# Expert input transpose moved from a transposing DMA to TensorE, with new staging, PSUM bank split and semaphores

A Trainium2 kernel in raw Bass, reviewed for correctness before it was run.

## The reference

~~~python
import numpy as np
import jax
import jax.numpy as jnp
def _softmax(x, axis=-1):
    return jax.nn.softmax(x, axis=axis)
def _gelu(x):
    return jax.nn.gelu(x, approximate=True)
def _silu(x):
    return jax.nn.silu(x)
def _sigmoid(x):
    return jax.nn.sigmoid(x)
def _layernorm(x, axis=-1, eps=1e-05):
    m = jnp.mean(x, axis=axis, keepdims=True)
    v = jnp.var(x, axis=axis, keepdims=True)
    return (x - m) / jnp.sqrt(v + eps)
def _scatter_add(tgt, idx, src, axis=0):
    return tgt.at[idx].add(src)
def _segment_sum(src, seg, n):
    return jax.ops.segment_sum(src, seg, n)
kernel_name = 'mk_lm_tower_d1_tok_ids1024_r4_ae537c'
def setup_inputs(seed: int=0):
    np.random.seed(seed)
    _w = jnp.asarray
    def _rec_inputs():
        import jax
        import jax.numpy as jnp
        _rk = jax.random.key(seed)
        x = jax.random.randint(jax.random.fold_in(_rk, 1), (2, 2048), 0, 64, jnp.int32)
        return x
    x = _rec_inputs()
    def _L0_tok_setup():
        import jax, jax.numpy as jnp
        import numpy as np
        N_FFT = 64
        HOP = 64
        NUM_FREQ = N_FFT // 2 + 1
        def _stft_mag(sig, window):
            L = sig.shape[1]
            pad = N_FFT // 2
            x = jnp.pad(sig, ((0, 0), (pad, pad)), mode='reflect')
            n_frames = 1 + L // HOP
            idx = jnp.arange(n_frames)[:, None] * HOP + jnp.arange(N_FFT)[None, :]
            frames = x[:, idx] * window
            spec = jnp.fft.rfft(frames, axis=-1)
            r, im = (spec.real, spec.imag)
            m2 = r * r + im * im
            mag = jnp.where(m2 == 0, 0.0, jnp.sqrt(jnp.where(m2 == 0, 1.0, m2)))
            return (mag, n_frames)
        def _linear_interp_last(feat, out_len):
            in_len = feat.shape[-1]
            coord = jnp.clip((jnp.arange(out_len) + 0.5) * (in_len / out_len) - 0.5, 0.0, in_len - 1.0)
            i0 = jnp.floor(coord).astype(jnp.int32)
            i1 = jnp.minimum(i0 + 1, in_len - 1)
            w = (coord - i0).astype(feat.dtype)
            return feat[..., i0] * (1.0 - w) + feat[..., i1] * w
        key = jax.random.key(seed)
        k0, k1, k2 = jax.random.split(key, 3)
        B, L, V, d_model = (2, 256, 64, 256)
        d_emb = int(d_model * 0.7)
        d_stft = d_model - d_emb
        input_ids = jax.random.randint(k0, (B, L), 0, V)
        emb_table = jax.random.normal(k1, (V, d_emb), jnp.float32) * 0.02
        proj_w = jax.random.normal(k2, (d_stft, V * NUM_FREQ), jnp.float32) * 0.02
        proj_b = jnp.zeros((d_stft,), jnp.float32)
        n = jnp.arange(N_FFT, dtype=jnp.float32)
        window = 0.5 * (1.0 - jnp.cos(2.0 * jnp.pi * n / N_FFT))
        return {'input_ids': input_ids, 'emb_table': emb_table, 'proj_w': proj_w, 'proj_b': proj_b, 'window': window}
    _L0_tok_all = _L0_tok_setup()
    _L0_tok_in = {k: v for k, v in _L0_tok_all.items() if k in ('emb_table', 'proj_w', 'proj_b', 'window')}
    del _L0_tok_all
    def _L0_attn_setup():
        import jax, jax.numpy as jnp
        import numpy as np
        H = 256
        W_CTX = 2
        def _local_attention(x, Wq, bq, Wk, bk, Wv, bv):
            B, S, Hd = x.shape
            Q = x @ Wq + bq
            K = x @ Wk + bk
            V = x @ Wv + bv
            w = W_CTX
            win = 2 * w + 1
            idx = jnp.arange(S)[:, None] + jnp.arange(-w, w + 1)[None, :]
            valid = (idx >= 0) & (idx < S)
            idx_c = jnp.clip(idx, 0, S - 1)
            Kw = K[:, idx_c]
            Vw = V[:, idx_c]
            scores = jnp.einsum('bsh,bswh->bsw', Q, Kw) / jnp.sqrt(jnp.float32(Hd))
            scores = jnp.where(valid[None], scores, -jnp.inf)
            probs = jax.nn.softmax(scores, axis=-1)
            return jnp.einsum('bsw,bswh->bsh', probs, Vw)
        key = jax.random.key(seed)
        ks = jax.random.split(key, 7)
        B, S = (4, 512)
        sd = 1.0 / np.sqrt(H)
        inp = {'sequence_output': jax.random.normal(ks[0], (B, S, H), dtype=jnp.float32), 'Wq': jax.random.uniform(ks[1], (H, H), jnp.float32, -sd, sd), 'bq': jax.random.uniform(ks[2], (H,), jnp.float32, -sd, sd), 'Wk': jax.random.uniform(ks[3], (H, H), jnp.float32, -sd, sd), 'bk': jax.random.uniform(ks[4], (H,), jnp.float32, -sd, sd), 'Wv': jax.random.uniform(ks[5], (H, H), jnp.float32, -sd, sd), 'bv': jax.random.uniform(ks[6], (H,), jnp.float32, -sd, sd)}
        return inp
    _L0_attn_all = _L0_attn_setup()
    _L0_attn_in = {k: v for k, v in _L0_attn_all.items() if k in ('Wq', 'bq', 'Wk', 'bk', 'Wv', 'bv')}
    del _L0_attn_all
    def _L0_ffn_setup():
        import math
        import jax, jax.numpy as jnp
        import numpy as np
        E = 8
        K = 2
        CF = 1.25
        D = 256
        F = 512
        B, S = (4, 512)
        key = jax.random.key(seed)
        ks = jax.random.split(key, 8)
        sd = 1.0 / math.sqrt(D)
        sf = 1.0 / math.sqrt(F)
        return {'x': jax.random.normal(ks[0], (B, S, D), jnp.float32), 'router_w': jax.random.normal(ks[1], (D, E), jnp.float32) * sd, 'router_b': jnp.zeros((E,), jnp.float32), 'w1': jax.random.normal(ks[2], (E, D, F), jnp.float32) * sd, 'b1': jax.random.normal(ks[3], (E, F), jnp.float32) * 0.01, 'w2': jax.random.normal(ks[4], (E, F, D), jnp.float32) * sf, 'b2': jax.random.normal(ks[5], (E, D), jnp.float32) * 0.01}
    _L0_ffn_all = _L0_ffn_setup()
    _L0_ffn_in = {k: v for k, v in _L0_ffn_all.items() if k in ('router_w', 'router_b', 'w1', 'b1', 'w2', 'b2')}
    del _L0_ffn_all
    return {'x': x, 'L0_tok_emb_table': _L0_tok_in['emb_table'], 'L0_tok_proj_w': _L0_tok_in['proj_w'], 'L0_tok_proj_b': _L0_tok_in['proj_b'], 'L0_tok_window': _L0_tok_in['window'], 'L0_attn_Wq': _L0_attn_in['Wq'], 'L0_attn_bq': _L0_attn_in['bq'], 'L0_attn_Wk': _L0_attn_in['Wk'], 'L0_attn_bk': _L0_attn_in['bk'], 'L0_attn_Wv': _L0_attn_in['Wv'], 'L0_attn_bv': _L0_attn_in['bv'], 'L0_ffn_router_w': _L0_ffn_in['router_w'], 'L0_ffn_router_b': _L0_ffn_in['router_b'], 'L0_ffn_w1': _L0_ffn_in['w1'], 'L0_ffn_b1': _L0_ffn_in['b1'], 'L0_ffn_w2': _L0_ffn_in['w2'], 'L0_ffn_b2': _L0_ffn_in['b2']}
def reference(x, L0_tok_emb_table, L0_tok_proj_w, L0_tok_proj_b, L0_tok_window, L0_attn_Wq, L0_attn_bq, L0_attn_Wk, L0_attn_bk, L0_attn_Wv, L0_attn_bv, L0_ffn_router_w, L0_ffn_router_b, L0_ffn_w1, L0_ffn_b1, L0_ffn_w2, L0_ffn_b2):
    import jax
    import jax.numpy as jnp
    def _L0_tok_ref(input_ids, emb_table, proj_w, proj_b, window):
        import jax, jax.numpy as jnp
        import numpy as np
        N_FFT = 64
        HOP = 64
        NUM_FREQ = N_FFT // 2 + 1
        def _stft_mag(sig, window):
            L = sig.shape[1]
            pad = N_FFT // 2
            x = jnp.pad(sig, ((0, 0), (pad, pad)), mode='reflect')
            n_frames = 1 + L // HOP
            idx = jnp.arange(n_frames)[:, None] * HOP + jnp.arange(N_FFT)[None, :]
            frames = x[:, idx] * window
            spec = jnp.fft.rfft(frames, axis=-1)
            r, im = (spec.real, spec.imag)
            m2 = r * r + im * im
            mag = jnp.where(m2 == 0, 0.0, jnp.sqrt(jnp.where(m2 == 0, 1.0, m2)))
            return (mag, n_frames)
        def _linear_interp_last(feat, out_len):
            in_len = feat.shape[-1]
            coord = jnp.clip((jnp.arange(out_len) + 0.5) * (in_len / out_len) - 0.5, 0.0, in_len - 1.0)
            i0 = jnp.floor(coord).astype(jnp.int32)
            i1 = jnp.minimum(i0 + 1, in_len - 1)
            w = (coord - i0).astype(feat.dtype)
            return feat[..., i0] * (1.0 - w) + feat[..., i1] * w
        B, L = input_ids.shape
        V = emb_table.shape[0]
        word_embeds = emb_table[input_ids]
        sig = jax.nn.one_hot(input_ids, V, dtype=jnp.float32)
        sig = jnp.transpose(sig, (0, 2, 1)).reshape(B * V, L)
        mag, T = _stft_mag(sig, window)
        feat = mag.reshape(B, V, T, NUM_FREQ).transpose(0, 3, 1, 2)
        feat = feat.reshape(B, NUM_FREQ * V, T)
        up = _linear_interp_last(feat, L)
        stft_feat = jnp.transpose(up, (0, 2, 1))
        stft_enc = stft_feat @ proj_w.T + proj_b
        return jnp.concatenate([word_embeds, stft_enc], axis=-1)
    def _L0_attn_ref(sequence_output, Wq, bq, Wk, bk, Wv, bv):
        import jax, jax.numpy as jnp
        import numpy as np
        H = 256
        W_CTX = 2
        def _local_attention(x, Wq, bq, Wk, bk, Wv, bv):
            B, S, Hd = x.shape
            Q = x @ Wq + bq
            K = x @ Wk + bk
            V = x @ Wv + bv
            w = W_CTX
            win = 2 * w + 1
            idx = jnp.arange(S)[:, None] + jnp.arange(-w, w + 1)[None, :]
            valid = (idx >= 0) & (idx < S)
            idx_c = jnp.clip(idx, 0, S - 1)
            Kw = K[:, idx_c]
            Vw = V[:, idx_c]
            scores = jnp.einsum('bsh,bswh->bsw', Q, Kw) / jnp.sqrt(jnp.float32(Hd))
            scores = jnp.where(valid[None], scores, -jnp.inf)
            probs = jax.nn.softmax(scores, axis=-1)
            return jnp.einsum('bsw,bswh->bsh', probs, Vw)
        return _local_attention(sequence_output, Wq, bq, Wk, bk, Wv, bv)
    def _L0_ffn_ref(x, router_w, router_b, w1, b1, w2, b2):
        import math
        import jax, jax.numpy as jnp
        import numpy as np
        E = 8
        K = 2
        CF = 1.25
        D = 256
        F = 512
        B, S = (4, 512)
        b, s, d = x.shape
        xf = x.reshape(-1, d)
        T = b * s
        A = T * K
        cap = max(1, int(math.ceil(CF * A / E)))
        logits = xf @ router_w + router_b
        probs = jax.nn.softmax(logits, axis=-1)
        topk_p, topk_i = jax.lax.top_k(probs, K)
        topk_p = topk_p / jnp.clip(topk_p.sum(-1, keepdims=True), 1e-09)
        a_tok = jnp.repeat(jnp.arange(T), K)
        a_exp = topk_i.reshape(-1)
        a_w = topk_p.reshape(-1)
        order = jnp.argsort(a_exp)
        se, st, sw = (a_exp[order], a_tok[order], a_w[order])
        counts = jnp.bincount(se, length=E)
        starts = jnp.cumsum(counts) - counts
        rank = jnp.arange(A) - starts[se]
        keep = rank < cap
        slot = jnp.where(keep, se * cap + rank, E * cap)
        buf = jnp.zeros((E * cap + 1, d), x.dtype).at[slot].set(xf[st])
        buf = buf[:-1].reshape(E, cap, d)
        h = jax.nn.gelu(jnp.einsum('ecd,edf->ecf', buf, w1) + b1[:, None, :], approximate=False)
        eo = jnp.einsum('ecf,efd->ecd', h, w2) + b2[:, None, :]
        eo_flat = jnp.concatenate([eo.reshape(E * cap, d), jnp.zeros((1, d), x.dtype)], axis=0)
        w = jnp.where(keep, sw, 0.0)[:, None]
        out = jnp.zeros_like(xf).at[st].add(eo_flat[slot] * w)
        return out.reshape(b, s, d)
    h = _L0_tok_ref(x, L0_tok_emb_table, L0_tok_proj_w, L0_tok_proj_b, L0_tok_window)
    h = h + _L0_attn_ref(_layernorm(h, axis=-1), L0_attn_Wq, L0_attn_bq, L0_attn_Wk, L0_attn_bk, L0_attn_Wv, L0_attn_bv)
    h = h + _L0_ffn_ref(_layernorm(h, axis=-1), L0_ffn_router_w, L0_ffn_router_b, L0_ffn_w1, L0_ffn_b1, L0_ffn_w2, L0_ffn_b2)
    return h
_drawn_inputs = setup_inputs
def setup_inputs(seed=0):
    import zlib
    import numpy as np
    out = dict(_drawn_inputs(seed))
    spreads = {'L0_tok_proj_b': (0.0, 0.1), 'L0_ffn_router_b': (0.0, 0.1)}
    factors = {'L0_attn_Wq': 8.0,
     'L0_attn_bq': 38.272,
     'L0_attn_Wk': 8.0,
     'L0_attn_bk': 64.0,
     'L0_ffn_b1': 8.0,
     'L0_ffn_b2': 7.482}
    for name, (base, spread) in spreads.items():
        noise = np.random.default_rng([zlib.crc32(name.encode()), seed]).standard_normal(out[name].shape)
        drawn = base * np.exp(spread * noise) if base else spread * noise
        out[name] = jnp.asarray(drawn.astype(out[name].dtype))
    for name, factor in factors.items():
        out[name] = (out[name] * factor).astype(out[name].dtype)
    return out
~~~

## The kernel before

This version passed the check below.

Parts that the change does not touch are left out, as marked.

~~~python
from contextlib import ExitStack
import numpy as np
import concourse.bass as bass
from concourse import mybir
ALU = mybir.AluOpType
ACT = mybir.ActivationFunctionType
AX = mybir.AxisListType
F32 = mybir.dt.float32
F16 = mybir.dt.float16
BF16 = mybir.dt.bfloat16
I32 = mybir.dt.int32
P = 128
B, L = 2, 2048
TOK = B * L
V, NF, FR = 64, 33, 33
H, DE = 256, 179
DS = H - DE
NFP = 17
KZ = V + FR + 1
GRP, NG = 512, TOK // 512
NT = TOK // P
TPG = GRP // P
WCTX = 2
WIN = GRP + 2 * WCTX
KEYS = P + 2 * WCTX
EVEN = KZ - 2
HW = WIN // 2
OW = H + 8 + 1
E, FF = 8, 512
CAP = 1280
ST = CAP // P
HS = ST // 2
HALF = HS * P
CH = HALF // 2
FT = FF // P
STAGES = 10
EXTRA = 384
XB = 3
GB = 4
HALVES = 2 * E
RING = 16
ROW = H + 16
META = E + 1
FAR = 32768.0
CHUNKS = ((0, 2), (2, 2), (4, 2), (6, 1), (7, 1))
EPS = 1e-5
DFT_SCALE = 256.0
X_SCALE = 16.0
W_SCALE = 256.0
FRAMES_PER_BANK = 512 // (2 * NFP)
C_DFT = 0
C_IOTA = C_DFT + 4 * NFP
C_PART = C_IOTA + P
C_ID = C_PART + 1
C_TRI = C_ID + P
C_SUM = C_TRI + P
C_ROW97 = C_SUM + (NG // 2) ** 2
C_TOK = C_ROW97 + KZ
C_PREF = C_TOK + NT
C_BASE = C_PREF + E
C_LIM = C_BASE + E
C_DUMP = C_LIM + E
C_PAD = C_DUMP + 2 * NT
NCONST = C_PAD + ST
def wait(eng, sem, value):
    if isinstance(value, int) and value <= 0:
        return
    eng.wait_ge(sem, value)
def build(nc, ids_frames, ids_win, window, emb, proj_w, proj_b, wq, wk, wv, bqk, bv, wr, br,
          w1, b1, w2, b2, consts, frames_of, masks, out):
    with ExitStack() as ctx:
        def sb(name, shape, dt=F32):
            return ctx.enter_context(nc.sbuf_tensor(name, shape, dt))
        def sem(name):
            return ctx.enter_context(nc.semaphore(name))
        w1s = sb("w1s", [P, 2, E, 2, FF], F16)
        w2s = sb("w2s", [P, 2, E, FT, H], F16)
        b1s = sb("b1s", [P, E, FT])
        con = sb("con", [P, NCONST])
        slots = sb("slots", [P, 2, NT], I32)
        counts = sb("counts", [P, NT, E], BF16)
        before = sb("before", [P, E])
        before_b = sb("before_b", [P, E], BF16)
        base_b = sb("base_b", [P, E], BF16)
        meta = sb("meta", [P, HALVES, HS, META], I32)
        tri_b = sb("tri_b", [P, P], BF16)
        ones_b = sb("ones_b", [P, P], BF16)
        sixteen = sb("sixteen", [P, TPG])
        reg_h = sb("reg_h", [P, NT * OW])
        reg_z = sb("reg_z", [P, NG * WIN + RING * ROW])
        reg_w = sb("reg_w", [P, 2048])
        reg_a = sb("reg_a", [P, 8960])
        reg_p = sb("reg_p", [P, 2 * TPG * H])
        reg_r = sb("reg_r", [P, 896])
        def carve(region, at, parts, dims, dt=F32, first=0):
            size = {F32: 4, I32: 4, F16: 2, BF16: 2}[dt]
            n = int(np.prod(dims))
            words = (n * size + 3) // 4
            ap = region[first:first + parts, at:at + words]
            if dt != F32:
                ap = ap.bitcast(dt)
            if len(dims) > 1:
                names = [f"d{i}" for i in range(len(dims))]
                ap = ap.rearrange(f"p ({' '.join(names)}) -> p {' '.join(names)}",
                                  **{m: d for m, d in zip(names[1:], dims[1:])})
            return ap
        onehot = carve(reg_h, 0, P, [B * FR, V], F16)
        sq = carve(reg_h, 2112, P, [B * FR, 2, NFP])
        sq_floor = carve(reg_h, 2112, P, [B * FR * NFP])
        m2 = carve(reg_h, 4356, P, [B * FR, NFP])
        root = carve(reg_h, 5478, P, [B * FR, NFP])
        mag = carve(reg_h, 6600, P, [NFP, B * FR])
        pw = carve(reg_a, 0, P, [NFP, DS])
        hc = reg_h[:, :].rearrange("p (t c) -> p t c", c=OW)
        hT = carve(reg_h, 0, P, [2, 2, FT, HALF], F16)
        y = carve(reg_h, 5120, P, [2, HS, H])
        gel = carve(reg_a, 0, P, [GB, CH])
        assert 7680 <= NT * OW and 6600 + NFP * B * FR <= NT * OW
        zall = carve(reg_z, 0, KZ, [NG, WIN])
        ids = carve(reg_z, NG * WIN, V, [NG, WIN], I32)
        x2w = carve(reg_z, NG * WIN, P, [RING, ROW])
        x2i = carve(reg_z, NG * WIN, P, [RING, ROW], I32)
        x2 = carve(reg_z, NG * WIN, P, [RING, 2 * ROW], F16)
        xT = carve(reg_z, 0, P, [XB, 4, HALF], F16)
        metaf = meta[:, :, :, :].bitcast(F32)
        assert XB * 4 * HALF // 2 <= NG * WIN
        stage = [carve(reg_w, 2 * FF * n, P, [2 * FF]) if n < 2 else
                 carve(reg_h, 2 * FF * (n - 2), P, [2 * FF]) for n in range(STAGES)]
        stage += stage[:2 * E - STAGES]
        mask = carve(reg_a, 0, P, [4, TPG, KEYS])
        used = 4 * TPG * KEYS
        def work(parts, dims, dt=F32):
            nonlocal used
            ap = carve(reg_a, used, parts, dims, dt)
            used += (int(np.prod(dims)) * (2 if dt in (F16, BF16) else 4) + 3) // 4
            return ap
        u = work(KZ, [WIN])
        zq = work(KZ, [GRP])
        gT = work(KZ, [GRP])
        sm = work(P, [TPG, KEYS])
        pr = work(P, [TPG, KEYS])
        zm, zm_odd = (carve(reg_a, used - k * TPG * KEYS, KZ, [2, HW]) for k in (1, 2))
        prT = work(P, [GRP])
        prE = work(2 * WCTX, [TPG, 32])
        ut = work(P, [TPG + 1, KZ])
        yT = work(KZ, [GRP])
        inv_std = work(KZ, [2, WIN])
        sd = work(NG // 2, [2, HW])
        rinv = work(NG // 2, [2, HW])
# ... lines 150 to 154 left out
        warm = work(P, [2])
        assert used <= 8960
        qT, kT, tvT = (carve(reg_a, 4 * TPG * KEYS + k, P, [2, B, KZ]) for k in (
            WIN + GRP, WIN, WIN + 2 * GRP + 2 * TPG * KEYS))
        cut = 0
        def route(dims, dt=F32):
# ... lines 161 to 169 left out
        newly = route([E])
        assert cut <= 896
        stats = sb("stats", [P, NT, 6])
        gap, var2, half_v, seed = (sb(n, [P, NT]) for n in ("gap", "var2", "half_v", "seed"))
# ... lines 174 to 187 left out
        wd = carve(reg_h, 7788, P, [2, 2 * NFP])
        wd_hi = carve(reg_h, 7856, P, [2, 2 * NFP], F16)
        wd16 = carve(reg_h, 7890, P, [2, 2 * NFP], F16)
        bv_s = carve(reg_h, 8192, 1, [H])
        pbs = carve(reg_h, 8192, P, [DS])
# ... lines 193 to 196 left out
        bank = [ctx.enter_context(nc.psum_tensor(f"bank{i}", [P, 512], F32)) for i in range(8)]
        bank_s = [bank[0], bank[1]]
        ranks = bank[5][:, 0:8 * E]
        slot_rows = nc.dram_tensor("slot_rows", [E * CAP + 2 * TOK, ROW], F32, kind="Internal").ap()
        slot_x = slot_rows.bitcast(F16)
        inv_dram = nc.dram_tensor("inv_rows", [NG, WIN], F32, kind="Internal").ap()
        ld_con_first = sem("ld_con_first")
# ... lines 204 to 216 left out
            "v_done", "v_chain", "tb_centred", "b_done", "b_ready"))
        tvT_done, tvT_ready, lr_done, tabs_ready = (sem(n) for n in (
            "tvT_done", "tvT_ready", "lr_done", "tabs_ready"))
        z_ready, mz_done, zm_ready, zm_used, sd_ready, rinv_ready, inv_landed, one_landed = (sem(n) for n in (
            "z_ready", "mz_done", "zm_ready", "zm_used", "sd_ready", "rinv_ready", "inv_landed", "one_landed"))
        u_ready, g_done, g_ready, s_done, masked, max_ready, nmax_ready = (sem(n) for n in (
            "u_ready", "g_done", "g_ready", "s_done", "masked", "max_ready", "nmax_ready"))
        exp_done, rec_ready, probs_ready, ut_done, ut_ready, pt_done = (sem(n) for n in (
            "exp_done", "rec_ready", "probs_ready", "ut_done", "ut_ready", "pt_done"))
        prT_ready, mix_done, mix_ready, zq_ready, o_done, hc_ready = (sem(n) for n in (
            "prT_ready", "mix_done", "mix_ready", "zq_ready", "o_done", "hc_ready"))
        stats_ready = sem("stats_ready")
        hout_ready, scaled, pair_hi, stage_free = (sem(n) for n in (
            "hout_ready", "scaled", "pair_hi", "stage_free"))
        var_chain, r_ready, x_hi, x_lo, rows_sent, fill_ready, filled = (sem(n) for n in (
            "var_chain", "r_ready", "x_hi", "x_lo", "rows_sent", "fill_ready", "filled"))
        rt_chain, logits_ready, exps_ready, counts_ready, ranks_done, ranks_read, slots_ready = (sem(n) for n in (
            "rt_chain", "logits_ready", "exps_ready", "counts_ready", "ranks_done", "ranks_read", "slots_ready"))
        l1_done, gelu_done, hi_ready, lo_ready = (sem(n) for n in (
            "l1_done", "gelu_done", "hi_ready", "lo_ready"))
        y_done, y_scaled, y_ready, b2_ready, misc_ready = (sem(n) for n in (
            "y_done", "y_scaled", "y_ready", "b2_ready", "misc_ready"))
        sent_low = [sem(f"sent_low{c}") for c in range(len(CHUNKS))]
        sent_high = [sem(f"sent_high{c}") for c in range(len(CHUNKS))]
        landed = [sem(f"landed{j}") for j in range(XB)]
        hout_sent = [sem(f"hout_sent{j}") for j in range(2)]
        scattered = [sem(f"scattered{j}") for j in range(2)]
        iota_f = con[:, C_IOTA:C_IOTA + P]
        part_f = con[:, C_PART:C_PART + 1]
        ident = con[:, C_ID:C_ID + P]
        def chunk_tiles(c):
            first, n = CHUNKS[c]
            return range(TPG * first, TPG * (first + n))
        def ended(g):
            return [c for c, (first, n) in enumerate(CHUNKS) if first + n - 1 == g]
        def chunk_of(n):
            return next(c for c in range(len(CHUNKS)) if n in chunk_tiles(c))
        w1_v = w1.rearrange("e (k p) f -> p e k f", p=P)
# ... lines 255 to 263 left out
        def _(sp):
# ... lines 265 to 297 left out
            def spread_inverse(g):
                wait(sp, u_ready, 2 * (g - 1))
                wait(sp, inv_landed, 32 * g)
                src = inv_dram[g:g + 1, :]
                sp.dma_start(inv_std[0:EVEN, g % 2, :], src.partition_broadcast(EVEN)).then_inc(inv_landed, 16)
# ... lines 303 to 308 left out
            spread_inverse(0)
            spread_inverse(1)
            send_inverse(1)
            spread_inverse(2)
            spread_inverse(3)
            for g in range(NG):
                if 4 <= g + 3 < NG:
                    spread_inverse(g + 3)
                send_residual(g)
            for j in range(2):
                sp.wait_ge(hout_sent[j], 8 * NG)
            sp.dma_start(b2s, b2.partition_broadcast(P)).then_inc(ld_b2, 16)
            for c in range(len(CHUNKS)):
                sp.wait_ge(sent_low[c], 16 * len(chunk_tiles(c)))
            for k in range(HALVES):
                if k == 2:
                    for c in range(len(CHUNKS)):
                        sp.wait_ge(sent_high[c], 16 * len(chunk_tiles(c)))
                wait(sp, l1_done, 8 * (k - XB + 1))
                sp.dma_start_transpose(out=xT[:, k % XB, :, :],
                                       in_=slot_x[k * HALF:(k + 1) * HALF, 0:2 * H]).then_inc(landed[k % XB], 16)
                sp.dma_start(meta[:, k, :, :],
                             slot_rows.bitcast(I32)[k * HALF:(k + 1) * HALF, H:H + META].rearrange(
                                 "(s p) c -> p s c", p=P)).then_inc(landed[k % XB], 16)
        @block.gpsimd
        def _(pool):
            nc.gpsimd.memset(ta[:, :, :], 0.0).then_inc(t_zero, 1)
            nc.gpsimd.memset(tb[:, :, :], 0.0).then_inc(t_zero, 1)
            nc.gpsimd.memset(sixteen[:, :], X_SCALE).then_inc(t_zero, 1)
            def pair_low(n):
                dst = (w1s, w2s)[n % 2]
                pool.wait_ge(pair_hi, n + 1)
                nc.gpsimd.tensor_tensor(dst[:, 1, n // 2, :, :].rearrange("p k c -> p (k c)"), stage[n],
                                        dst[:, 0, n // 2, :, :].rearrange("p k c -> p (k c)"),
                                        ALU.subtract).then_inc(stage_free, 1)
            for n in range(2 * E):
                pair_low(n)
            pool.wait_ge(filled, 16 * (E + 1))
            def send_rows(c, side, tiles=None):
# ... lines 348 to 363 left out
            for j in range(2):
                pool.wait_ge(hout_sent[j], 8 * NG)
            for k in range(HALVES):
                pool.wait_ge(landed[k % XB], 32 * (k // XB + 1))
                for j in range(2):
                    wait(pool, scattered[j], 80 * (k // 2))
                for s in range(HS):
                    pool.wait_ge(y_ready, HS * k + s + 1)
                    nc.gpsimd.indirect_dma_start(
                        out=out.rearrange("t p c -> (t p) c"),
# ... lines 374 to 378 left out
        def _(act):
            act.wait_ge(t_zero, 3)
            nc.scalar.activation(warm[:, 0:1], sixteen[:, 0:1], ACT.Sqrt)
            def pair_high(n):
                act.wait_ge(ld_stage[n % STAGES], 16 * (n // STAGES + 1))
                nc.scalar.activation(stage[n], stage[n], ACT.Copy, scale=W_SCALE).then_inc(scaled, 1)
                act.wait_ge(scaled, n + 1)
                nc.scalar.activation((w1s, w2s)[n % 2][:, 0, n // 2, :, :].rearrange("p k c -> p (k c)"), stage[n],
                                     ACT.Copy).then_inc(pair_hi, 1)
            for c, (first, n) in enumerate(chunks):
                act.wait_ge(dft_done, c + 1)
# ... lines 390 to 397 left out
            nc.scalar.activation(mall[:, :, :].rearrange("p b k -> p (b k)"), bank[5][0:KZ, 0:B * KZ],
                                 ACT.Copy).then_inc(m_ready, 1)
            pair_high(2)
            act.wait_ge(q_done, 1)
            nc.scalar.activation(qT[:, :, :, :].rearrange("p j b k -> p (j b k)"), bank[6][:, 0:2 * B * KZ],
                                 ACT.Copy).then_inc(qk_copied, 1)
            act.wait_ge(k_done, 1)
            nc.scalar.activation(kT[:, :, :, :].rearrange("p j b k -> p (j b k)"), bank[7][:, 0:2 * B * KZ],
                                 ACT.Copy).then_inc(qk_copied, 1)
            pair_high(3)
            pair_high(4)
            act.wait_ge(b_done, 1)
            nc.scalar.activation(ball[:, :, :].rearrange("p b k -> p (b k)"), bank[4][0:KZ, 0:B * KZ],
                                 ACT.Copy, scale=H ** -0.5).then_inc(b_ready, 1)
            for half in range(2):
                for n in (range(5, 8), range(8, 12))[half]:
                    pair_high(n)
                act.wait_ge(zm_used, NG // 2 * (half + 1))
                wait(act, rinv_ready, half)
                for hf in range(2):
                    nc.scalar.activation(sd[:, hf, :], bank[2 + hf][0:NG // 2, 0:HW], ACT.Sqrt, scale=1.0 / H,
# ... lines 419 to 425 left out
            def copy_g(g):
                act.wait_ge(g_done, g + 1)
                wait(act, s_done, g)
                nc.scalar.activation(gT, bank[4][0:KZ, :], ACT.Copy).then_inc(g_ready, 1)
            def copy_ut(g):
                act.wait_ge(ut_done, g + 1)
                wait(act, mix_done, g)
                nc.scalar.activation(ut[:, 0:TPG, :].rearrange("p t k -> p (t k)"), bank[5][:, 0:TPG * KZ],
                                     ACT.Copy).then_inc(ut_ready, 1)
                nc.scalar.activation(ut[0:2 * WCTX, TPG, :], bank[5][0:2 * WCTX, TPG * KZ:(TPG + 1) * KZ],
                                     ACT.Copy).then_inc(ut_ready, 1)
            def exps(g, t):
                if t == 0:
                    act.wait_ge(nmax_ready, g + 1)
                    wait(act, pt_done, g)
                nc.scalar.activation(pr[:, t, :], sm[:, t, :], ACT.Exp, bias=nmx[:, t:t + 1],
                                     accum_out=psum_row[:, t:t + 1]).then_inc(exp_done, 1)
            def copy_prT(g):
                act.wait_ge(pt_done, g + 1)
                wait(act, mix_done, g)
                nc.scalar.activation(prT, bank[3][:, :], ACT.Copy).then_inc(prT_ready, 1)
                nc.scalar.activation(prE.rearrange("p t q -> p (t q)"), bank[7][0:2 * WCTX, EXTRA:EXTRA + TPG * 32],
                                     ACT.Copy).then_inc(prT_ready, 1)
            def rows_high(c, tiles):
                act.wait_ge(r_ready, c + 1)
# ... lines 451 to 458 left out
            def residual_rows(g):
                wait(act, hout_sent[g % 2], 16 * (g // 2))
                for t in range(TPG):
                    n = TPG * g + t
# ... lines 463 to 469 left out
            def attend(g):
                more, more2 = g + 1 < NG, g + 2 < NG
                act.wait_ge(mix_done, g + 1)
                wait(act, o_done, TPG * g)
                nc.scalar.activation(yT, bank[2][0:KZ, :], ACT.Copy).then_inc(mix_ready, 1)
                if more:
                    copy_ut(g + 1)
# ... lines 477 to 480 left out
                for t, then_exps in enumerate(((0, 1), (2, 3), (), ())):
                    n = TPG * g + t
                    act.wait_ge(o_done, n + 1)
                    nc.scalar.activation(hc[:, n, :], bank[6 + t % 2][:, 0:OW], ACT.Copy).then_inc(hc_ready, 1)
                    if more:
                        for to in then_exps:
# ... lines 487 to 496 left out
                    tiles = chunk_tiles(c)
                    rows_high(c, tiles if len(tiles) == TPG else tiles[:6])
                residual_rows(g)
            copy_g(0)
            pair_high(12)
            copy_ut(0)
            for t in range(TPG):
                exps(0, t)
            pair_high(13)
            copy_prT(0)
            copy_g(1)
            pair_high(14)
            pair_high(15)
            for g in range(NG):
                attend(g)
            last = len(CHUNKS) - 1
            route_exps(last)
            rows_high(last, chunk_tiles(last))
            def gelus(k):
                e = k // 2
                for f in range(FT):
                    for c in range(2):
                        n = 8 * k + 2 * f + c
                        act.wait_ge(l1_done, n + 1)
                        wait(act, lo_ready, n - GB + 1)
                        nc.scalar.activation(gel[:, n % GB, :], bank[n % 4][:, 0:CH], ACT.Gelu,
                                             bias=b1s[:, e, f:f + 1],
                                             scale=1.0 / (X_SCALE * W_SCALE)).then_inc(gelu_done, 1)
            def weighted(k):
                e = k // 2
                act.wait_ge(landed[k % XB], 32 * (k // XB + 1))
                wait(act, scattered[k % 2], 80 * e)
                for s in range(HS):
                    n = HS * k + s
                    act.wait_ge(y_done, n + 1)
                    nc.scalar.activation(y[:, k % 2, s, :], bank[4 + n % 4][:, 0:H], ACT.Copy,
                                         scale=metaf[:, k, s, 1 + e:2 + e]).then_inc(y_scaled, 1)
            act.wait_ge(ld_bias, 16)
            gelus(0)
            for k in range(1, HALVES - 1):
                gelus(k)
                weighted(k - 1)
            weighted(HALVES - 2)
            gelus(HALVES - 1)
            weighted(HALVES - 1)
        @block.vector
        def _(dve):
            chain = {}
            def then(ins, s):
                chain[id(s)] = chain.get(id(s), 0) + 1
                ins.then_inc(s, 1)
                dve.wait_ge(s, chain[id(s)])
            dve.wait_ge(ld_con_first, 16)
            dve.wait_ge(ld_ids, 32)
            wdf = wd.rearrange("p a b -> p (a b)")
            then(nc.vector.tensor_scalar(wdf, con[:, C_DFT:C_DFT + 4 * NFP], win_s[:, 0:1], DFT_SCALE,
                                         ALU.mult, ALU.mult), wd_chain)
            then(nc.vector.tensor_copy(wd_hi.rearrange("p a b -> p (a b)"), wdf), wd_chain)
            nc.vector.tensor_copy(wd16[0:V, :, :], wd_hi[0:V, :, :]).then_inc(wd_ready, 1)
            nc.vector.tensor_tensor(wd16[V:P, :, :], wd[V:P, :, :], wd_hi[V:P, :, :],
                                    ALU.subtract).then_inc(wd_ready, 1)
            for first, n in chunks:
                nc.vector.tensor_tensor(
                    onehot[:, first:first + n, :],
                    ids_f[:, first:first + n].unsqueeze(2).to_broadcast([P, n, V]),
                    con[:, C_IOTA:C_IOTA + V].unsqueeze(1).to_broadcast([P, n, V]),
                    ALU.is_equal).then_inc(oh_ready, 1)
            dve.wait_ge(ld_win, 16)
            dve.wait_ge(ld_con, 16)
            nc.vector.tensor_scalar(zall[0:V, :, :].rearrange("p g w -> p (g w)"),
                                    ids.rearrange("p g w -> p (g w)"), part_f[0:V, :], None,
                                    ALU.is_equal).then_inc(z_ready, 1)
            nc.vector.memset(epsr[:, :], EPS).then_inc(misc_ready, 1)
            nc.vector.tensor_copy(tri_b[:, :], con[:, C_TRI:C_TRI + P]).then_inc(misc_ready, 1)
            nc.vector.memset(ones_b[:, :], 1.0).then_inc(misc_ready, 1)
            nc.vector.tensor_copy(base_b[:, :], con[:, C_BASE:C_BASE + E]).then_inc(misc_ready, 1)
            nc.vector.memset(before[:, :], 0.0).then_inc(misc_ready, 1)
            dve.wait_ge(z_ready, 1)
            nc.vector.memset(x2w, 0.0).then_inc(fill_ready, 1)
            dve.wait_ge(fill_ready, 1)
            nc.vector.tensor_copy(x2i[:, 0:ST, H], con[:, C_PAD:C_PAD + ST]).then_inc(fill_ready, 1)
            dve.wait_ge(sq_done, len(chunks))
            nc.vector.tensor_tensor(m2, sq[:, :, 0, :], sq[:, :, 1, :], ALU.add).then_inc(m2_done, 1)
            dve.wait_ge(m2_done, 1)
            nc.vector.tensor_scalar(sq_floor, m2.rearrange("p f j -> p (f j)"), 1e-30, None,
                                    ALU.max).then_inc(m2_done, 1)
            dve.wait_ge(root_done, 1)
            nc.vector.scalar_tensor_tensor(mag.rearrange("p j f -> p f j"), m2, 0.0, root, ALU.is_gt,
                                           ALU.mult).then_inc(mag_done, 1)
            dve.wait_ge(ld_pw, 32)
            dve.wait_ge(ld_emb, 32)
            dve.wait_ge(t_zero, 3)
            dve.wait_ge(enc_done, 1)
            then(nc.vector.tensor_tensor(ta[V:V + FR, :, DE:H],
                                         bank[1][V:V + FR, 0:B * DS].rearrange("p (b d) -> p b d", b=B),
                                         pbs[V:V + FR, :].unsqueeze(1).to_broadcast([FR, B, DS]),
# ... lines 593 to 619 left out
            def invert(half):
                dve.wait_ge(sd_ready, 2 * (half + 1))
                wait(dve, rows_sent, 16 * half)
                nc.vector.reciprocal(rinv.rearrange("p h w -> p (h w)"),
                                     sd.rearrange("p h w -> p (h w)")).then_inc(rinv_ready, 1)
# ... lines 625 to 635 left out
            def normed(g):
                dve.wait_ge(b_ready, 1)
                wait(dve, ut_done, g)
                nc.vector.tensor_copy(bcur, ball[:, g // (NG // B), :]).then_inc(u_ready, 1)
                dve.wait_ge(one_landed, 16)
                dve.wait_ge(inv_landed, 32 * (g + 1))
                nc.vector.tensor_tensor(u, zall[:, g, :], inv_std[:, g % 2, :], ALU.mult).then_inc(u_ready, 1)
            def scores(g):
                dve.wait_ge(s_done, g + 1)
                wait(dve, exp_done, TPG * g)
                m = mask[:, g % 4, :, :]
                for hf in range(2):
# ... lines 648 to 660 left out
            def queries(g):
                wait(dve, o_done, TPG * g)
                nc.vector.tensor_copy(zq, zall[:, g, WCTX:WCTX + GRP]).then_inc(zq_ready, 1)
            def spreads(g):
# ... lines 665 to 844 left out
            def pairs(k):
                if k == 0:
                    dve.wait_ge(sent_high[last], 16 * len(chunk_tiles(last)))
                wait(dve, y_done, HS * (k - 1))
                for f in range(FT):
                    for c in range(2):
                        n = 8 * k + 2 * f + c
                        dve.wait_ge(gelu_done, n + 1)
                        cols = slice(c * CH, (c + 1) * CH)
                        ts(hT[:, k % 2, 0, f, cols], gel[:, n % GB, :], X_SCALE, None, ALU.mult).then_inc(hi_ready, 1)
                        dve.wait_ge(hi_ready, n + 1)
                        stt(hT[:, k % 2, 1, f, cols], gel[:, n % GB, :], X_SCALE, hT[:, k % 2, 0, f, cols],
                            ALU.mult, ALU.subtract).then_inc(lo_ready, 1)
            def biased(k):
                e = k // 2
                for s in range(HS):
                    dve.wait_ge(y_scaled, HS * k + s + 1)
                    stt(y[:, k % 2, s, :], b2s[:, e, :], metaf[:, k, s, 1 + e:2 + e], y[:, k % 2, s, :],
                        ALU.mult, ALU.add).then_inc(y_ready, 1)
# ... lines 864 to 872 left out
        def _(pe):
# ... lines 874 to 965 left out
            def table_times_u(g):
                pe.wait_ge(u_ready, 2 * (g + 1))
                wait(pe, g_ready, g)
                mm(bank[4][0:KZ, :], bcur, u[:, WCTX:WCTX + GRP], start=True, stop=True).then_inc(g_done, 1)
            def scores(g):
                pe.wait_ge(g_ready, g + 1)
                wait(pe, masked, 2 * g)
                for t in range(TPG):
                    last = mm(bank_s[t // 2][:, (t % 2) * KEYS:(t % 2 + 1) * KEYS], gT[:, t * P:(t + 1) * P],
                              u[:, t * P:t * P + KEYS], start=True, stop=True)
                last.then_inc(s_done, 1)
                wait(pe, ut_ready, 2 * g)
                for t in range(TPG):
                    nc.tensor.transpose(bank[5][:, t * KZ:(t + 1) * KZ], u[:, t * P:(t + 1) * P],
                                        ident[0:KZ, 0:KZ])
                nc.tensor.transpose(bank[5][0:2 * WCTX, TPG * KZ:(TPG + 1) * KZ], u[:, GRP:WIN],
                                    ident[0:KZ, 0:KZ]).then_inc(ut_done, 1)
            def turn_probs(g):
                pe.wait_ge(probs_ready, g + 1)
                if g == 0:
                    pe.wait_ge(tabs_ready, 2)
                wait(pe, prT_ready, 2 * g)
                wait(pe, hc_ready, TPG * g)
                for t in range(TPG):
                    nc.tensor.transpose(bank[3][:, t * P:(t + 1) * P], pr[:, t, 0:P], ident)
# ... lines 991 to 993 left out
            def mix(g):
                pe.wait_ge(prT_ready, 2 * (g + 1))
                pe.wait_ge(ut_ready, 2 * (g + 1))
                wait(pe, mix_ready, g)
                for t in range(TPG):
                    mm(bank[2][0:KZ, t * P:(t + 1) * P], ut[:, t, :], prT[:, t * P:(t + 1) * P],
                       start=True, stop=False)
                    last = mm(bank[2][0:KZ, (t + 1) * P - 32:(t + 1) * P], ut[0:2 * WCTX, t + 1, :],
                              prE[:, t, :], start=False, stop=True)
                last.then_inc(mix_done, 1)
            def residual(g):
# ... lines 1005 to 1007 left out
                for t in range(TPG):
                    wait(pe, hc_ready, TPG * g + t - 1)
                    mm(bank[6 + t % 2][:, 0:OW], zq[:, t * P:(t + 1) * P], ta_b, start=True, stop=False)
                    mm(bank[6 + t % 2][:, 0:OW], yT[:, t * P:(t + 1) * P], tb_b, start=False,
                       stop=True).then_inc(o_done, 1)
            def rank(c):
# ... lines 1014 to 1016 left out
                pe.wait_ge(counts_ready, c + 1)
                pe.wait_ge(misc_ready, 5)
                pe.wait_ge(ut_ready, 2 * min(first + groups + 2, NG))
                cells = counts[:, tiles[0]:tiles[-1] + 1, :]
                mm(ranks[:, 0:n * E], tri_b[:, :], cells.rearrange("p t e -> p (t e)"), start=True, stop=False)
                if c:
                    mm(ranks[:, 0:n * E].rearrange("p (t e) -> p t e", e=E), ones_b[:, :],
                       before_b[:, :].unsqueeze(1).to_broadcast([P, n, E]), start=False, stop=False)
                for t in range(n - 1):
                    mm(ranks[:, (t + 1) * E:n * E].rearrange("p (t e) -> p t e", e=E), ones_b[:, :],
                       cells[:, t:t + 1, :].to_broadcast([P, n - 1 - t, E]), start=False, stop=False)
                mm(ranks[:, 0:n * E].rearrange("p (t e) -> p t e", e=E), ones_b[0:1, :],
                   base_b[0:1, :].unsqueeze(1).to_broadcast([1, n, E]), start=False, stop=True).then_inc(ranks_done, 1)
            def attend(g):
                more, more2 = g + 1 < NG, g + 2 < NG
                mix(g)
                if more:
                    for c in ended(g - 2):
                        pe.wait_ge(ranks_read, c + 1)
                    scores(g + 1)
                residual(g)
                if more:
                    turn_probs(g + 1)
                if more2:
                    table_times_u(g + 2)
                for c in ended(g - 1):
                    rank(c)
            table_times_u(0)
            scores(0)
            turn_probs(0)
            table_times_u(1)
            for g in range(NG):
                attend(g)
            rank(len(CHUNKS) - 1)
            def layer1(k):
                e = k // 2
                pe.wait_ge(landed[k % XB], 32 * (k // XB + 1))
                for f in range(FT):
                    for c in range(2):
                        n = 8 * k + 2 * f + c
                        wait(pe, gelu_done, n - 3)
                        for kt in range(2):
                            for wp, xp in ((0, 0), (0, 1), (1, 0)):
                                last = mm(bank[n % 4][:, 0:CH], w1s[:, wp, e, kt, f * P:(f + 1) * P],
                                          xT[:, k % XB, 2 * xp + kt, c * CH:(c + 1) * CH],
                                          start=(kt == 0 and wp == 0 and xp == 0), stop=(kt == 1 and wp == 1))
                        last.then_inc(l1_done, 1)
            def layer2(k):
                e = k // 2
                pe.wait_ge(lo_ready, 8 * (k + 1))
                for s in range(HS):
                    n = HS * k + s
                    wait(pe, y_scaled, n - 3)
                    for f in range(FT):
                        for hp, wp in ((0, 0), (0, 1), (1, 0)):
                            last = mm(bank[4 + n % 4][:, 0:H], hT[:, k % 2, hp, f, s * P:(s + 1) * P],
                                      w2s[:, wp, e, f, :],
                                      start=(f == 0 and hp == 0 and wp == 0), stop=(f == FT - 1 and hp == 1))
                    last.then_inc(y_done, 1)
            pe.wait_ge(stage_free, 2 * E)
            layer1(0)
            for k in range(1, HALVES - 1):
                layer1(k)
                layer2(k - 1)
            layer2(HALVES - 2)
            layer1(HALVES - 1)
            layer2(HALVES - 1)
def constants():
    con = np.zeros((P, NCONST), np.float32)
    n = np.arange(V)
    dft = np.zeros((V, 2, 2, NFP), np.float64)
    for par in range(2):
        for j in range(NFP):
            f = 2 * j + par
            if f < NF:
                turn = (f * n) % V
                dft[:, par, 0, j] = np.cos(2 * np.pi * turn / V)
                dft[:, par, 1, j] = np.where(turn % (V // 2) == 0, 0.0, -np.sin(2 * np.pi * turn / V))
                dft[:, par, 0, j] = np.where(turn % (V // 2) == V // 4, 0.0, dft[:, par, 0, j])
    con[:, C_DFT:C_DFT + 4 * NFP] = np.tile(dft.reshape(V, -1), (2, 1))
# ... lines 1097 to 1116 left out
    np.add.at(z, (i1, t), w)
    frames_of = np.zeros((FR + 1, NG, WIN), np.float32)
    frames_of[FR] = 1.0
    masks = np.full((P, NG // B, TPG, KEYS), -1e30, np.float32)
    for g in range(NG):
        first = (g % (NG // B)) * GRP - WCTX
        for c in range(WIN):
            if 0 <= first + c < L:
                frames_of[:FR, g, c] = z[:, first + c]
# ... lines 1126 to 1132 left out
def kernel(**inputs):
# ... lines 1134 to 1139 left out
    ids_frames = np.ascontiguousarray(
        np.tile(np.stack([padded[:, f * V:f * V + V] for f in range(FR)], 1).reshape(B * FR, V).T, (2, 1)))
# ... lines 1142 to 1149 left out
    arrays = {
        "ids_frames": ids_frames, "ids_win": ids_win, "window": np.tile(a["L0_tok_window"].reshape(V, 1), (2, 1)),
# ... lines 1152 to 1158 left out
    aps = [nc.dram_tensor(name, v.shape, mybir.dt.from_np(v.dtype), kind="ExternalInput").ap()
           for name, v in arrays.items()]
    out = nc.dram_tensor("out", (NT + ST, P, H), F32, kind="ExternalOutput").ap()
# ... lines 1162 to 1165 left out
~~~

## The change

The FFN phase used to read each half expert's rows with a transposing DMA straight into `xT`. This version loads the rows in natural layout into a three-deep `xg` ring with a plain DMA. TensorE then transposes them in fp16 through PSUM banks 0 and 1, and ScalarE copies the result into a two-deep `xT`. Layer 1 is narrowed to banks 2 and 3, and the transposes for half `k + 2` are interleaved with layer 2 of half `k` so that they stay off the critical path.

~~~diff
--- before.py
+++ after.py
@@ -82,8 +82,9 @@
         before = sb("before", [P, E])
         before_b = sb("before_b", [P, E], BF16)
         base_b = sb("base_b", [P, E], BF16)
         meta = sb("meta", [P, HALVES, HS, META], I32)
+        ident16 = sb("ident16", [P, P], F16)
         tri_b = sb("tri_b", [P, P], BF16)
         ones_b = sb("ones_b", [P, P], BF16)
         sixteen = sb("sixteen", [P, TPG])
         reg_h = sb("reg_h", [P, NT * OW])
@@ -120,11 +121,12 @@
         ids = carve(reg_z, NG * WIN, V, [NG, WIN], I32)
         x2w = carve(reg_z, NG * WIN, P, [RING, ROW])
         x2i = carve(reg_z, NG * WIN, P, [RING, ROW], I32)
         x2 = carve(reg_z, NG * WIN, P, [RING, 2 * ROW], F16)
-        xT = carve(reg_z, 0, P, [XB, 4, HALF], F16)
+        xT = carve(reg_z, 0, P, [2, 4, HALF], F16)
+        xg = carve(reg_a, GB * CH, P, [XB, HS, 2 * H], F16)
         metaf = meta[:, :, :, :].bitcast(F32)
-        assert XB * 4 * HALF // 2 <= NG * WIN
+        assert 2 * 4 * HALF // 2 <= NG * WIN and GB * CH + XB * HS * H <= 8960
         stage = [carve(reg_w, 2 * FF * n, P, [2 * FF]) if n < 2 else
                  carve(reg_h, 2 * FF * (n - 2), P, [2 * FF]) for n in range(STAGES)]
         stage += stage[:2 * E - STAGES]
         mask = carve(reg_a, 0, P, [4, TPG, KEYS])
@@ -231,10 +233,10 @@
         var_chain, r_ready, x_hi, x_lo, rows_sent, fill_ready, filled = (sem(n) for n in (
             "var_chain", "r_ready", "x_hi", "x_lo", "rows_sent", "fill_ready", "filled"))
         rt_chain, logits_ready, exps_ready, counts_ready, ranks_done, ranks_read, slots_ready = (sem(n) for n in (
             "rt_chain", "logits_ready", "exps_ready", "counts_ready", "ranks_done", "ranks_read", "slots_ready"))
-        l1_done, gelu_done, hi_ready, lo_ready = (sem(n) for n in (
-            "l1_done", "gelu_done", "hi_ready", "lo_ready"))
+        xt_done, xt_ready, l1_done, gelu_done, hi_ready, lo_ready = (sem(n) for n in (
+            "xt_done", "xt_ready", "l1_done", "gelu_done", "hi_ready", "lo_ready"))
         y_done, y_scaled, y_ready, b2_ready, misc_ready = (sem(n) for n in (
             "y_done", "y_scaled", "y_ready", "b2_ready", "misc_ready"))
         sent_low = [sem(f"sent_low{c}") for c in range(len(CHUNKS))]
         sent_high = [sem(f"sent_high{c}") for c in range(len(CHUNKS))]
@@ -323,11 +325,11 @@
             for k in range(HALVES):
                 if k == 2:
                     for c in range(len(CHUNKS)):
                         sp.wait_ge(sent_high[c], 16 * len(chunk_tiles(c)))
-                wait(sp, l1_done, 8 * (k - XB + 1))
-                sp.dma_start_transpose(out=xT[:, k % XB, :, :],
-                                       in_=slot_x[k * HALF:(k + 1) * HALF, 0:2 * H]).then_inc(landed[k % XB], 16)
+                wait(sp, xt_done, HS * (k - XB + 1))
+                sp.dma_start(xg[:, k % XB, :, :], slot_x[k * HALF:(k + 1) * HALF, 0:2 * H].rearrange(
+                    "(s p) c -> p s c", p=P)).then_inc(landed[k % XB], 16)
                 sp.dma_start(meta[:, k, :, :],
                              slot_rows.bitcast(I32)[k * HALF:(k + 1) * HALF, H:H + META].rearrange(
                                  "(s p) c -> p s c", p=P)).then_inc(landed[k % XB], 16)
         @block.gpsimd
@@ -511,29 +513,42 @@
                 attend(g)
             last = len(CHUNKS) - 1
             route_exps(last)
             rows_high(last, chunk_tiles(last))
+            def rows_T(k, s):
+                n = HS * k + s
+                act.wait_ge(xt_done, n + 1)
+                if s == 0:
+                    wait(act, l1_done, 8 * (k - 1))
+                tx = bank[n % 2][:, 0:256].bitcast(F16).rearrange("p (c n) -> p c n", c=4)
+                nc.scalar.activation(xT[:, k % 2, :, s * P:(s + 1) * P], tx, ACT.Copy).then_inc(xt_ready, 1)
             def gelus(k):
                 e = k // 2
                 for f in range(FT):
                     for c in range(2):
                         n = 8 * k + 2 * f + c
                         act.wait_ge(l1_done, n + 1)
                         wait(act, lo_ready, n - GB + 1)
-                        nc.scalar.activation(gel[:, n % GB, :], bank[n % 4][:, 0:CH], ACT.Gelu,
+                        nc.scalar.activation(gel[:, n % GB, :], bank[2 + n % 2][:, 0:CH], ACT.Gelu,
                                              bias=b1s[:, e, f:f + 1],
                                              scale=1.0 / (X_SCALE * W_SCALE)).then_inc(gelu_done, 1)
             def weighted(k):
                 e = k // 2
                 act.wait_ge(landed[k % XB], 32 * (k // XB + 1))
                 wait(act, scattered[k % 2], 80 * e)
                 for s in range(HS):
                     n = HS * k + s
+                    if k + 2 < HALVES:
+                        rows_T(k + 2, s)
                     act.wait_ge(y_done, n + 1)
                     nc.scalar.activation(y[:, k % 2, s, :], bank[4 + n % 4][:, 0:H], ACT.Copy,
                                          scale=metaf[:, k, s, 1 + e:2 + e]).then_inc(y_scaled, 1)
             act.wait_ge(ld_bias, 16)
+            for s in range(HS):
+                rows_T(0, s)
             gelus(0)
+            for s in range(HS):
+                rows_T(1, s)
             for k in range(1, HALVES - 1):
                 gelus(k)
                 weighted(k - 1)
             weighted(HALVES - 2)
@@ -570,8 +585,9 @@
             nc.vector.tensor_copy(tri_b[:, :], con[:, C_TRI:C_TRI + P]).then_inc(misc_ready, 1)
             nc.vector.memset(ones_b[:, :], 1.0).then_inc(misc_ready, 1)
             nc.vector.tensor_copy(base_b[:, :], con[:, C_BASE:C_BASE + E]).then_inc(misc_ready, 1)
             nc.vector.memset(before[:, :], 0.0).then_inc(misc_ready, 1)
+            nc.vector.tensor_copy(ident16[:, :], ident).then_inc(misc_ready, 1)
             dve.wait_ge(z_ready, 1)
             nc.vector.memset(x2w, 0.0).then_inc(fill_ready, 1)
             dve.wait_ge(fill_ready, 1)
             nc.vector.tensor_copy(x2i[:, 0:ST, H], con[:, C_PAD:C_PAD + ST]).then_inc(fill_ready, 1)
@@ -1047,35 +1063,51 @@
             table_times_u(1)
             for g in range(NG):
                 attend(g)
             rank(len(CHUNKS) - 1)
+            def rows_T(k, s):
+                n = HS * k + s
+                pe.wait_ge(landed[k % XB], 32 * (k // XB + 1))
+                wait(pe, xt_ready, n - 1)
+                tx = bank[n % 2][:, 0:256].bitcast(F16)
+                for c in range(4):
+                    last = nc.tensor.transpose(tx[:, c * P:(c + 1) * P], xg[:, k % XB, s, c * P:(c + 1) * P],
+                                               ident16[:, :])
+                last.then_inc(xt_done, 1)
             def layer1(k):
                 e = k // 2
-                pe.wait_ge(landed[k % XB], 32 * (k // XB + 1))
+                pe.wait_ge(xt_ready, HS * (k + 1))
                 for f in range(FT):
                     for c in range(2):
                         n = 8 * k + 2 * f + c
-                        wait(pe, gelu_done, n - 3)
+                        wait(pe, gelu_done, n - 1)
                         for kt in range(2):
                             for wp, xp in ((0, 0), (0, 1), (1, 0)):
-                                last = mm(bank[n % 4][:, 0:CH], w1s[:, wp, e, kt, f * P:(f + 1) * P],
-                                          xT[:, k % XB, 2 * xp + kt, c * CH:(c + 1) * CH],
+                                last = mm(bank[2 + n % 2][:, 0:CH], w1s[:, wp, e, kt, f * P:(f + 1) * P],
+                                          xT[:, k % 2, 2 * xp + kt, c * CH:(c + 1) * CH],
                                           start=(kt == 0 and wp == 0 and xp == 0), stop=(kt == 1 and wp == 1))
                         last.then_inc(l1_done, 1)
             def layer2(k):
                 e = k // 2
                 pe.wait_ge(lo_ready, 8 * (k + 1))
                 for s in range(HS):
                     n = HS * k + s
+                    if k + 2 < HALVES:
+                        rows_T(k + 2, s)
                     wait(pe, y_scaled, n - 3)
                     for f in range(FT):
                         for hp, wp in ((0, 0), (0, 1), (1, 0)):
                             last = mm(bank[4 + n % 4][:, 0:H], hT[:, k % 2, hp, f, s * P:(s + 1) * P],
                                       w2s[:, wp, e, f, :],
                                       start=(f == 0 and hp == 0 and wp == 0), stop=(f == FT - 1 and hp == 1))
                     last.then_inc(y_done, 1)
             pe.wait_ge(stage_free, 2 * E)
+            pe.wait_ge(misc_ready, 6)
+            for s in range(HS):
+                rows_T(0, s)
             layer1(0)
+            for s in range(HS):
+                rows_T(1, s)
             for k in range(1, HALVES - 1):
                 layer1(k)
                 layer2(k - 1)
             layer2(HALVES - 2)
~~~

## The check

The check is the build for the chip, then a run in the instruction-level simulator with its race detector on. The run must end, and the outputs must be finite and agree with the reference within bounds. The ways it can end:

A. it passes
B. a data race: two accesses to the same memory (SBUF, PSUM or DRAM) that nothing orders, a PSUM bank conflict among them
C. a semaphore race: a wait that different increments can meet, or an increment or clear that is not ordered with a wait and can change what the wait sees
D. deadlock or hang: instructions wait on each other for ever, whether the build finds the cycle, the simulator stops, or the run times out
E. NaN or inf turns up in an output or on the way
F. wrong values: finite, but they differ from the reference by more than the check allows
G. a read of memory that was never written or still holds another tile's data, or an access out of bounds
H. the build refuses the kernel: no space, an operand or instruction that the hardware rules do not allow, or a check of the builder such as low-precision accumulation
I. the chip stops the program with an error

## The review, before the run

**Overlay of `xg` on `reg_a` (least trusted).** `HALF`=640 and `CH`=320, so `gel` takes words 0–1280 and `xg` takes 1280 + 3·5·256 = 5120.
- That range covers masks 1280–2112, `u` 2112–2628, `zq`, `gT`, `sm`, `pr` up to 4708, and the first part of `prT`.
- SP issues the first load only after `sp.wait_ge(hout_sent[j], 8 * NG)` and all `sent_low`.
- The group-7 residual rows follow `hc_ready`, hence `o_done`, hence PE's reads of `yT`, `zq`, `prT`, `pr`, `u` and `gT`. DVE's mask reads and ACT's exps lie further upstream.
- The remaining doubt is a hidden carve used by late routing. The visible routing scratch is in `reg_r`, and the hidden `work` tiles start past 8414.

**`xT` on `reg_z`.** It takes 2·4·640/2 = 2560 words. This is below `NG * WIN` = 4128, so the `x2` ring is untouched. `zall` is dead by the same chain.

**`xg` reuse.** Load `k` waits `xt_done >= HS * (k - XB + 1)`. For k=3 that is 5, meaning all of `rows_T(0)`. For k=15 it is 65, reached in `layer2(10)`, while `rows_T(15)` runs in `layer2(13)`.

**`landed` counts.** Each half adds 32. Load k+3 is issued only after PE waited for the full 32 of k, so partial counts cannot mix. The later waits by ACT and Pool for the same value have the same form as before.

**Transpose banks.** Unit n uses bank n%2, and PE waits `xt_ready >= n - 1`, so ACT's copy of unit n−2 is finished. ACT waits `xt_done >= n + 1`. Both engines issue n in order 0–79. The earlier score reads of banks 0 and 1 are ordered through `landed`.

**Layer 1 banks.** `bank[2 + n % 2]` with `gelu_done >= n - 1` frees exactly unit n−2. Layer 2 keeps banks 4–7, so no bank is shared between stages.

**`xT` slots.** Slot k%2 was last read by `layer1(k-2)`, which ends at `l1_done` = 8(k−1). That is the value ACT waits for at s=0. Layer 1 waits `xt_ready >= HS * (k + 1)`.

**Deadlock.** PE runs T0, L1(0), T1, L1(1), L2(0) with T2, L1(2), and so on. ACT runs T0, G0, T1, G1, W0 with T2, G2.
- In step s, T(k+2,s) precedes the `y_done` product on PE and the `y_done` wait on ACT, so the orders agree.
- PE at s=2 needs ACT's copy at s=0, which needs PE's earlier transpose.
- At the tail, T15 sits in L2(13) and W13. L1(15) n=122 needs a gelu after W14, and L2(14) already precedes L1(15).

**`ident16`.** It is the sixth `misc_ready` increment, all visible ones on DVE in order. PE waits for 6 before the first transpose, and the older wait for 5 still holds.

**Layout.** `(s p) c -> p s c` puts row s·128+p on partition p. Block c lands at `xT[:, :, c, s*P + n]`, matching index `2 * xp + kt` (hi blocks 0 and 1, lo blocks 2 and 3). `meta` uses the same row order.

**Legality.** The Trainium skill's "PSUM — Partial Sum Buffer" page lets a transpose write its input dtype, and says 2-byte outputs land correctly in unit-step, even, word-aligned runs. Each run here is 128 fp16 at a multiple of 256 bytes. ScalarE may read fp16 from PSUM. `Copy` back to fp16 is exact, and nothing accumulates in these banks.

**Initialisation.** The 16·640 rows are exactly `E * CAP`, the same rows the old transfer read. All 128 partitions of `xg` are loaded.

**Space.** `ident16` adds 256 bytes per partition. Visible allocations come to about 193 KiB against roughly 208 KiB usable, with some allocations hidden.

Chances: A 86%, B 5%, C 2%, D 2%, E 1%, F 1%, G 1%, H 2%, I 0%.

Forecast: A

## The result

The version passed the check. It also gave the right result on a Trainium2 chip.

## An earlier try

An earlier version of this change failed with a data race:

~~~text
RaceCondition: Single-core race (core 0)
WRITE(reg_z) without proper synchronization with prior op READ(reg_z) that updates sent_high3 to 16, but this WRITE only waited on sent_high3 >= 0. Both are SDMA packets (numbered per (queue, engine) ring, over the whole run, in the order their producers registered them): prior is packets on SWDGE queue 0 (qPoolDynamic) engines 0,1,2,3,4,5,6,7,8,9,10,11,12,13,14,15 (#56 on engine 0); current is packets on HWDGE queue of SP (qSPDynamicHW) engines 0,1,2,3,4,5,6,7,8,9,10,11,12,13,14,15 (#66 on engine 0): different DMA queues, and nothing but a waited semaphore orders packets across queues. Remedy [cut]
Prior Instruction I-480 :  PL DMACopy out=[dt.float32@slot_rows_set:[[272, 18432], [1, 272]]] in=[dt.float32@reg_z_set+6304:[[8480, 128], [1, 272]], dt.int32@slots_set+56:[[64, 128], [1, 1]], R[Pool_last_index_478]] queue=qPoolDynamic mode=Copy oob_is_err=True cce_op=AluOpType.bypass single_packet=False ant_dge_precooked=False  update:S[sent_high3]+=16
[cut]
~~~

From that version to this one:

~~~diff
--- before.py
+++ after.py
@@ -117,21 +117,21 @@
         y = carve(reg_h, 5120, P, [2, HS, H])
         gel = carve(reg_a, 0, P, [GB, CH])
         assert 7680 <= NT * OW and 6600 + NFP * B * FR <= NT * OW
         zall = carve(reg_z, 0, KZ, [NG, WIN])
         ids = carve(reg_z, NG * WIN, V, [NG, WIN], I32)
         x2w = carve(reg_z, NG * WIN, P, [RING, ROW])
         x2i = carve(reg_z, NG * WIN, P, [RING, ROW], I32)
         x2 = carve(reg_z, NG * WIN, P, [RING, 2 * ROW], F16)
         xT = carve(reg_z, 0, P, [2, 4, HALF], F16)
-        xg = carve(reg_z, NG * WIN, P, [XB, HS, 2 * H], F16)
+        xg = carve(reg_a, GB * CH, P, [XB, HS, 2 * H], F16)
         metaf = meta[:, :, :, :].bitcast(F32)
-        assert 2 * 4 * HALF // 2 <= NG * WIN and XB * HS * H <= RING * ROW
+        assert 2 * 4 * HALF // 2 <= NG * WIN and GB * CH + XB * HS * H <= 8960
         stage = [carve(reg_w, 2 * FF * n, P, [2 * FF]) if n < 2 else
                  carve(reg_h, 2 * FF * (n - 2), P, [2 * FF]) for n in range(STAGES)]
         stage += stage[:2 * E - STAGES]
         mask = carve(reg_a, 0, P, [4, TPG, KEYS])
         used = 4 * TPG * KEYS
         def work(parts, dims, dt=F32):
             nonlocal used
             ap = carve(reg_a, used, parts, dims, dt)
             used += (int(np.prod(dims)) * (2 if dt in (F16, BF16) else 4) + 3) // 4
~~~

## Why

The change succeeds because every recycled piece of memory has a wait covering its last earlier user.

**Where `xg` lies.** The earlier try decides this point. Its only shown difference, besides the assert, is the placement `xg = carve(reg_z, NG * WIN, P, [XB, HS, 2 * H], F16)`, on top of the `x2` ring.
- The printed read starts at `reg_z_set+6304`, and 6304 − 4128 = 2176 = 8·272, which is ring slot 8.
- Its index offset is 56 = 32 + 24, so it is the high side of tile 24, and 24 % 16 = 8.
- An `xg` slot is 5·256 = 1280 words. Ring words 2176–2448 lie in slot 1 (1280–2560).
- Slot 1 is first written by the load for k=1. SP waits for `sent_high` only under `if k == 2:`, so that load had waited for `sent_low` but, as the message says, not for `sent_high3`. The scatter could still be reading the row being overwritten.
- The assert `XB * HS * H <= RING * ROW` held (3840 ≤ 4352), but it compares sizes and not lifetimes.

In the kernel before the change, the transfers wrote `xT` at words 0–3840 of `reg_z`, below the ring, so the late `sent_high` wait did no harm there.

The passing version puts `xg` at words 1280–5120 of `reg_a`. Those words last held, as far as shown, masks, `u`, `zq`, `gT`, `sm`, `pr` and part of `prT`, all attention data. SP passes `sp.wait_ge(hout_sent[j], 8 * NG)` first, which is 64 on each of two semaphores. The shown lines lead back from there through `hc_ready` and `o_done` to PE's last reads. `send_residual` and part of `residual_rows` are left out, so that link rests on the clean detector run.

**`xT`.** It now ends at word 2·4·640/2 = 2560, still below the ring. For k ≥ 2, slot k%2 was last read by `layer1(k - 2)`. ACT runs `rows_T(k, 0)` after `gelus(k - 1)`, which already waited for `l1_done` up to 8k, so `wait(act, l1_done, 8 * (k - 1))` is met with room.

**`xg` reuse.** `wait(sp, xt_done, HS * (k - XB + 1))` needs all five units of half k−3. A count one half too low would let the load overwrite rows that PE has yet to transpose (not run).

**Transpose banks.** Unit n uses `bank[n % 2]`. `wait(pe, xt_ready, n - 1)` means that units 0 to n−2 are copied out. A value of n−2 would let PE write a bank that ACT may still be reading (not run).

**Layer 1 banks.** With two banks, `wait(pe, gelu_done, n - 1)` frees unit n−2. Keeping the old `n - 3` would cover only the units up to n−4 (not run).

**Order of work.** PE issues T(k+2, s) before layer 2's unit s. ACT calls `rows_T(k + 2, s)` before `act.wait_ge(y_done, n + 1)`. The two orders match, so neither engine waits on something the other reaches later.

**Accumulation.** The Trainium skill's PSUM page says that a 2-byte transpose clears the bank's written bits and never accumulates. Banks 0 and 1 hold nothing else in this phase, so no open sum is disturbed.

The runs do not settle whether moving the `sent_high` wait earlier would have saved the old placement, nor whether the change is faster.

## On a chip

The result states that this version also gave the right result on a Trainium2 chip, so its outputs are confirmed there for the run made. By the Trainium skill's "PSUM — Partial Sum Buffer" page, colliding accesses to one bank and quadrant are not arbitrated by the hardware, so on a chip too the engines are kept apart by the waits on `xt_done`, `xt_ready`, `l1_done` and `gelu_done`. One right result does not cover every timing.

## The review in hindsight

The forecast was right. The deciding step was to name the overlay as the place of least trust and to work out its extent: `gel` to word 1280, `xg` to 5120, then the tiles beneath. It next asked what SP had waited for before the first load, namely `hout_sent` and `sent_low`. That is the question the earlier try failed on, with `xg` lying on memory whose last reader was covered by `sent_high` instead.

The line on `xT`, "so the `x2` ring is untouched", is correct and matters more than its length suggests, because that ring can still be read by high-side scatters when halves 0 and 1 are loaded. The counts for `xt_done`, `xt_ready`, `gelu_done` and `l1_done` all check out against the loops, as does the tail case at n=122. The review also kept its remaining doubt where it belonged, on carves among the lines left out. No real flaw stands out.

## What to carry to other kernels

When a buffer is laid over an older region, list the last reads and writes of every word it covers, by each engine and by DMA, and find the wait that covers each of them before the first write. A size assert says nothing about lifetime: the earlier try met its assert and still raced. If the code waits for some completions early and for others only at a later trip, check each early trip against the late set. When a ring goes from four banks to two, recompute the wait offset that belongs to it.
